# A change to a kernel

A Trainium2 kernel in raw Bass. Each change is traced through the code before it is run; then its result is given, and at the end why.

## The inputs

From the reference program:

~~~python
kernel_name = 'mk_seq_postln_d1_jaxref_r8_3904c6'
_drawn_inputs = setup_inputs
def setup_inputs(seed: int=0):
    np.random.seed(seed)
    _w = jnp.asarray
    def _L0_attn_setup():
        import jax, jax.numpy as jnp
        import numpy as np
        D_MODEL, N_HEADS, BATCH, SEQ = (128, 16, 2, 256)
        def get_freqs(seq, n_dim):
            inv_freq = 1.0 / 10000.0 ** (jnp.arange(0, n_dim, 2, dtype=jnp.float32) / n_dim)
            pos = jnp.arange(seq, dtype=jnp.float32)
            return pos[:, None] * inv_freq[None, :]
        def rope(x, freq):
            cos = jnp.cos(freq)[None, :, None, :]
            sin = jnp.sin(freq)[None, :, None, :]
            x1, x2 = (x[..., ::2], x[..., 1::2])
            r1 = x1 * cos - x2 * sin
            r2 = x1 * sin + x2 * cos
            return jnp.stack([r1, r2], axis=-1).reshape(x.shape)
        key = jax.random.key(seed)
        ks = jax.random.split(key, 5)
        w_scale = 0.01
        return {'x': jax.random.normal(ks[0], (BATCH, SEQ, D_MODEL), dtype=jnp.float32), 'qw': jax.random.normal(ks[1], (D_MODEL, D_MODEL), dtype=jnp.float32) * w_scale, 'kw': jax.random.normal(ks[2], (D_MODEL, D_MODEL), dtype=jnp.float32) * w_scale, 'vw': jax.random.normal(ks[3], (D_MODEL, D_MODEL), dtype=jnp.float32) * w_scale, 'ow': jax.random.normal(ks[4], (D_MODEL, D_MODEL), dtype=jnp.float32) * w_scale}
    _L0_attn_in = _L0_attn_setup()
    def _L0_ffn_setup():
        import jax, jax.numpy as jnp
        import numpy as np
        B, S, D, F, E, K = (4, 256, 128, 512, 4, 2)
        key = jax.random.key(seed)
        k = jax.random.split(key, 6)
        x = jax.random.normal(k[0], (B, S, D), jnp.float32)
        router_w = jax.random.normal(k[1], (D, E), jnp.float32) * D ** (-0.5)
        router_b = jnp.zeros((E,), jnp.float32)
        w1 = jax.random.normal(k[2], (E, D, F), jnp.float32) * 0.02
        w3 = jax.random.normal(k[3], (E, D, F), jnp.float32) * 0.02
        w2 = jax.random.normal(k[4], (E, F, D), jnp.float32) * 0.02
        return {'x': x, 'router_w': router_w, 'router_b': router_b, 'w1': w1, 'w3': w3, 'w2': w2}
    _L0_ffn_in = _L0_ffn_setup()
    _d = {'L0_attn_x': _L0_attn_in['x'], 'L0_attn_qw': _L0_attn_in['qw'], 'L0_attn_kw': _L0_attn_in['kw'], 'L0_attn_vw': _L0_attn_in['vw'], 'L0_attn_ow': _L0_attn_in['ow'], 'L0_ffn_router_w': _L0_ffn_in['router_w'], 'L0_ffn_router_b': _L0_ffn_in['router_b'], 'L0_ffn_w1': _L0_ffn_in['w1'], 'L0_ffn_w3': _L0_ffn_in['w3'], 'L0_ffn_w2': _L0_ffn_in['w2']}
    _x0 = _d['L0_attn_x']
    _d['L0_attn_x'] = jax.random.normal(jax.random.fold_in(jax.random.key(seed), 1), (2, 1024, 128), dtype=_x0.dtype)
    del _x0
    return _d
def setup_inputs(seed=0):
    import zlib
    import numpy as np
    out = dict(_drawn_inputs(seed))
    spreads = {'L0_ffn_router_b': (0.0, 0.8)}
    factors = {'L0_attn_qw': 8.0,
     'L0_attn_kw': 8.0,
     'L0_attn_vw': 8.0,
     'L0_attn_ow': 8.0,
     'L0_ffn_router_w': 8.0,
     'L0_ffn_w1': 6.408,
     'L0_ffn_w3': 6.392,
     'L0_ffn_w2': 6.372}
    for name, (base, spread) in spreads.items():
        noise = np.random.default_rng([zlib.crc32(name.encode()), seed]).standard_normal(out[name].shape)
        drawn = base * np.exp(spread * noise) if base else spread * noise
        out[name] = jnp.asarray(drawn.astype(out[name].dtype))
    for name, factor in factors.items():
        out[name] = (out[name] * factor).astype(out[name].dtype)
    return out
~~~

## The kernel

This version passes the check below. Parts that the changes do not touch are left out, as marked.

~~~python
from contextlib import ExitStack
import numpy as np
import concourse.bass as bass
from concourse import mybir
F32 = mybir.dt.float32
F32R = mybir.dt.float32r
BF16 = mybir.dt.bfloat16
ALU = mybir.AluOpType
ACT = mybir.ActivationFunctionType
AX = mybir.AxisListType
P = 128
B, S, D = 2, 1024, 128
H = 16
DH = D // H
E, F = 4, 512
T = B * S
EPS = 1e-5
GH = 4
QD = P // GH
NG = H // GH
GROUPS = B * NG
CH = 512
NC = S // CH
CHUNKS = T // CH
TI = CH // P
NB = CH // QD
KT = S // P
QROWS = 3 * DH + 2
KROWS = 3 * DH
MASKED = -1e30
FT = F // P
UNITS = E * FT
S_UNITS = [(0, j, 0) for j in range(CH // QD)]
S_UNITS += [(1, j, half) for j in range(CH // QD, S // QD) for half in range(2)]
T_UNITS = [(c, kt, h) for c in range(NC) for kt in range(TI * (c + 1)) for h in range(GH)]
NS = len(S_UNITS)
NT = len(T_UNITS)
SEG_S = [sum(u[0] == c for u in S_UNITS) for c in range(NC)]
SEG_T = [sum(u[0] == c for u in T_UNITS) for c in range(NC)]
NPV = NT // GH
SB = 3
TB = 3
HB = 4
PB = 3
C_STEPS = 14
C_FROM, C_EVERY = 6, 3
PROJ_FIRST = 6
PROJ_AT = (4, 9, 13)
S_LATE, S_EARLY = 0, 2
# ... lines 50 to 54 left out
    def s_work(units):
        return sum(60 + min(CH, QD * (j + 1) - half * CH) for _, j, half in units)
    def t_work(units):
        return sum(60 + CH - P * max(0, kt - TI * c) for (c, kt, _), _ in units)
# ... lines 59 to 100 left out
PROLOGUE = stage_plan(True, False)
STEADY = stage_plan(True, True)
LAST = stage_plan(False, True)
SMALL_0 = sum(x[0] in ("MROWS", "NORM") for x in PROLOGUE)
SMALL = sum(x[0] in ("MROWS", "NORM") for x in STEADY)
PIECE = 3 * E * F // (GROUPS - 2)
assert NS % SB == 0 and NT % TB == 0 and NPV % PB == 0
W2_LAG = 3
EO_STEP = FT + W2_LAG
TR_STEP = EO_STEP + 1
Y_STEP = TR_STEP + 1
VAR_STEP = Y_STEP + UNITS - FT
RSTD_STEP = VAR_STEP + 1
Z_STEP = VAR_STEP + 2
HEAD = Z_STEP + 1 - UNITS
assert HEAD + C_STEPS <= HEAD + UNITS and Y_STEP + UNITS > Z_STEP
def transformer_block(nc, x_tok, x_feat, qw, kw, vw, ow, router_w, router_b, w_all,
# ... lines 118 to 120 left out
    with ctx:
        def sb(name, shape, dt=F32):
            return ctx.enter_context(nc.sbuf_tensor(name, shape, dt))
        def sem(name):
            return ctx.enter_context(nc.semaphore(name))
        bank = [ctx.enter_context(nc.psum_tensor(f"bank{i}", [P, CH], F32)) for i in range(8)]
        s_bank, t_bank, o_bank, small_bank = bank[0:3], bank[3:6], bank[6], bank[7]
        q_dram = nc.dram_tensor("q_scratch", (B * H, QROWS, S), F32).ap()
        k_dram = nc.dram_tensor("k_scratch", (B * H, QD, S), F32).ap()
        cos_sb, sin_sb = sb("cos_sb", [P, S]), sb("sin_sb", [P, S])
        ident = sb("ident", [P, P])
        mask_f = sb("mask_f", [P, QD])
        ident_b, mask_b = sb("ident_b", [P, P], BF16), sb("mask_b", [P, QD], BF16)
        tri = sb("tri", [P, 2, E * E])
        wqk = sb("wqk", [P, 4, D])
        wv, wo = sb("wv", [P, D]), sb("wo", [P, D])
        rw, rb = sb("rw", [P, E]), sb("rb", [P, E])
        xT = sb("xT", [P, T])
        x_res = sb("x_res", [P, T // P, D])
        w_raw = sb("w_raw", [P, PIECE])
        w_hi, w_lo = sb("w_hi", [P, 3 * E * F], F32R), sb("w_lo", [P, 3 * E * F], F32R)
        by_cos, by_sin = sb("by_cos", [P, 2, CH]), sb("by_sin", [P, 2, CH])
        roped = sb("roped", [P, 2, CH])
        rope_hi, rope_lo = sb("rope_hi", [P, 2, CH]), sb("rope_lo", [P, 2, CH])
        q_op = [sb(f"q_op{u}", [P, S // QD, GH, QD], F32R) for u in range(2)]
        k_op = [sb(f"k_op{u}", [P, S], F32R) for u in range(2)]
        v_op = [sb(f"v_op{u}", [P, KT, GH, QD]) for u in range(2)]
        num = sb("num", [P, PB, GH, CH])
        maxima = sb("maxima", [P, 2, S // QD])
        neg_max = [sb(f"neg_max{c}", [P, 2 * CH // QD]) for c in range(NC)]
        max_rows = [sb(f"max_rows{c}", [2 * CH // QD, P]) for c in range(NC)]
        o_sb = [sb(f"o_sb{c}", [P, CH]) for c in range(NC)]
        rden = sb("rden", [P, TI, GH])
        merged = sb("merged", [P, GROUPS + 1, S // P, QD])
        v_tok = sb("v_tok", [P, T // P, D])
        mg_w, mg_t, x1_w, x1_tw = (sb(n, [P, CH]) for n in ("mg_w", "mg_t", "x1_w", "x1_tw"))
        resid = sb("resid", [P, CH])
        x1 = xT[:, :].rearrange("p (t d) -> p t d", d=D)
        flat = [q_op[u][:, :, :, :].rearrange("p j h q -> p (j h q)") for u in range(2)]
        x1_hi, x1_lo = flat[0][:, 0:T], flat[0][:, T:2 * T]
        stats, mv = sb("stats", [P, TI, 6]), sb("mv", [P, TI, 2])
        veps, rstd, minus_half = sb("veps", [P, TI]), sb("rstd", [P, TI]), sb("minus_half", [P, TI])
        logits = sb("logits", [P, TI, E])
        gt, ge = sb("gt", [P, TI, E, E]), sb("ge", [P, TI, E, E])
        rank, chosen = sb("rank", [P, TI, E]), sb("chosen", [P, TI, E])
        top, gate_w, second = sb("top", [P, TI]), sb("gate_w", [P, TI, E]), sb("second", [P, TI])
        gates = sb("gates", [P, T // P, E])
        hid_hi, hid_lo = (flat[1][:, i * HB * CH:(i + 1) * HB * CH].rearrange("p (n t) -> p n t", n=HB)
                          for i in range(2))
        hid, silu_sb, eo_sb = num[:, 0, :, :], num[:, 1, 0:2, :], num[:, 1, 2:4, :]
        y_sb, z_sb = (num[:, 2, i, :].rearrange("p (i d) -> p i d", i=TI) for i in range(2))
        ld_proj, ld_v, ld_tab, ld_res, ld_small = (sem(n) for n in (
            "ld_proj", "ld_v", "ld_tab", "ld_res", "ld_small"))
        ld_x = [sem(f"ld_x{ch}") for ch in range(CHUNKS)]
        ld_w = sem("ld_w")
        zeros_stored = sem("zeros_stored")
        ops_filled = sem("ops_filled")
        q_loaded = [[sem(f"q_loaded{u}{c}") for c in range(NC)] for u in range(2)]
        k_loaded = [[sem(f"k_loaded{u}{c}") for c in range(NC)] for u in range(2)]
        v_laid = [sem(f"v_laid{u}") for u in range(2)]
        rot_ready, proj_ready, turned, roped_ready, hi_ready, lo_ready = (sem(n) for n in (
            "rot_ready", "proj_ready", "turned", "roped_ready", "hi_ready", "lo_ready"))
        hilo_stored = [sem(f"hilo_stored{i}") for i in range(2)]
        v_proj, v_cleared, v_copied = (sem(n) for n in ("v_proj", "v_cleared", "v_copied"))
        s_ready, s_reduced = sem("s_ready"), sem("s_reduced")
        t_ready, t_exped = sem("t_ready"), sem("t_exped")
        masked, pv_done, o_copied = sem("masked"), sem("pv_done"), sem("o_copied")
        max_split, small_ready, small_read = sem("max_split"), sem("small_ready"), sem("small_read")
        rows_loaded = [sem(f"rows_loaded{c}") for c in range(NC)]
        dve_step, dve_turn, pool_turn = sem("dve_step"), sem("dve_turn"), sem("pool_turn")
        w_split, w_hi_done, small_cast = sem("w_split"), sem("w_hi_done"), sem("small_cast")
        c_mg, c_mgt, c_mgs, c_y, c_var, c_rstd, c_x1, c_x1t, c_hi, c_log, c_lo, c_tanh, c_store, c_top = (
            sem(n) for n in ("c_mg", "c_mgt", "c_mgs", "c_y", "c_var", "c_rstd", "c_x1", "c_x1t",
                             "c_hi", "c_log", "c_lo", "c_tanh", "c_store", "c_top"))
        c_done = sem("c_done")
        f_ab, f_silu, f_hid, f_hi, f_lo, f_eo, f_tr, f_y = (sem(n) for n in (
            "f_ab", "f_silu", "f_hid", "f_hi", "f_lo", "f_eo", "f_tr", "f_y"))
        f_w2 = sem("f_w2")
        c_step, f_step = sem("c_step"), sem("f_step")
        f_var, f_rstd, f_z = sem("f_var"), sem("f_rstd"), sem("f_z")
        out_stored = sem("out_stored")
        block = ctx.enter_context(nc.Block())
        @block.sync
        def _(sp):
            sp.sem_inc(out_stored, 16)
            for w, i in ((qw, 0), (kw, 2)):
                sp.dma_start(wqk[:, i, :], w).then_inc(ld_proj, 16)
            for ch in range(CHUNKS):
                sp.dma_start(xT[:, ch * CH:(ch + 1) * CH], x_feat[:, ch * CH:(ch + 1) * CH]).then_inc(ld_x[ch], 16)
                if ch == 0:
                    sp.dma_start(cos_sb[:, :], cos_t).then_inc(ld_tab, 16)
                    sp.dma_start(sin_sb[:, :], sin_t).then_inc(ld_tab, 16)
                    sp.dma_start(wv[:, :], vw).then_inc(ld_v, 16)
            for dst, src in ((ident[:, :], ident_d), (mask_f[:, :], mask_d)):
                sp.dma_start(dst, src).then_inc(ld_small, 16)
            sp.wait_ge(ops_filled, 1)
            sp.dma_start(q_dram[:, KROWS:QROWS, :],
                         flat[0][0:B * H * 2, 0:S].bitcast(F32))\
                .then_inc(zeros_stored, 16)
            sp.wait_ge(ops_filled, 2)
            for b in range(B):
                sp.dma_start(k_dram[b * H:(b + 1) * H, KROWS:QD, :], k_op[0][:, :].bitcast(F32))\
                    .then_inc(zeros_stored, 16)
            def load_q(n, u, c):
                for h in range(GH):
                    sp.dma_start(q_op[u][h * QD:h * QD + QROWS, c * NB:(c + 1) * NB, h, :].bitcast(F32),
                                 q_dram[bass.ds(n * GH + h, 1), :, c * CH:(c + 1) * CH]
                                 .rearrange("g r t -> (g r) t")).then_inc(q_loaded[u][c], 16)
            def load_k(n, u, c):
                sp.dma_start(k_op[u][:, c * CH:(c + 1) * CH].bitcast(F32),
                             k_dram[bass.ds(n * GH, GH), :, c * CH:(c + 1) * CH]
                             .rearrange("g r t -> (g r) t")).then_inc(k_loaded[u][c], 16)
            def store(n):
                ch, is_k = divmod(n, 2)
                b, c = divmod(ch, NC)
                cols = slice(c * CH, (c + 1) * CH)
                heads = slice(b * H, (b + 1) * H)
                dram = k_dram if is_k else q_dram
                hi_at, lo_at = ((0, 2), 1) if is_k else ((0, 1), 2)
                sp.wait_ge(hi_ready, n + 1)
                for r in hi_at:
                    sp.dma_start(dram[heads, r * DH:(r + 1) * DH, cols],
                                 rope_hi[:, n % 2, :])\
                        .then_inc(hilo_stored[n % 2], 16)
                sp.wait_ge(lo_ready, n + 1)
                sp.dma_start(dram[heads, lo_at * DH:(lo_at + 1) * DH, cols],
                             rope_lo[:, n % 2, :])\
                    .then_inc(hilo_stored[n % 2], 16)
            def stored(chunks):
                for i in range(2):
                    sp.wait_ge(hilo_stored[i], 3 * 16 * chunks)
            for n in range(2 * NC):
                store(n)
                if n == 2 * NC - 2:
                    sp.wait_ge(zeros_stored, 16 * (1 + B))
                    stored(1)
                    load_q(0, 0, 0)
                    load_k(0, 0, 0)
# ... lines 259 to 272 left out
            def stage(plan, s, u, small, load=False):
                n = s - 1
                v = 1 - u
                for step in plan:
# ... lines 277 to 290 left out
                    if step == ("T", 1, TI, 0, 0):
                        sp.wait_ge(t_ready, NT * n + SEG_T[0] + TI * GH)
                        load_k(s + 1, v, 0)
                        sp.wait_ge(w_split, 1 + n)
                        sp.dma_start(w_raw[:, :], w_all[:, bass.ds(n * PIECE, PIECE)]).then_inc(ld_w, 16)
                    if step == ("END",):
                        sp.wait_ge(t_ready, NT * n + NT)
# ... lines 298 to 305 left out
            with sp.Fori(0, CHUNKS) as ch:
                sp.wait_ge(f_z, 1 + ch + 1)
                sp.dma_start(out[bass.ds(ch * CH, CH), :].rearrange("(t p) d -> p t d", p=P), z_sb[:, :, :])\
                    .then_inc(out_stored, 16)
            sp.wait_ge(out_stored, 16 * CHUNKS + 16)
        @block.gpsimd
        def _(pool):
# ... lines 313 to 325 left out
            def lay_v(g, b, u):
                pool.tensor_copy(v_op[u][:, :, :, 0:DH],
                                 v_tok[:, bass.ds(b * KT, KT), bass.ds(g * GH * DH, GH * DH)]
                                 .rearrange("p k (h d) -> p k h d", h=GH)).then_inc(v_laid[u], 1)
            def stage(plan, n, u, split=False):
                for step in plan:
# ... lines 332 to 348 left out
                    if split and step == ("T", 0, 0, GH - 1, 1):
                        pool.wait_ge(w_hi_done, n + 1)
                        pool.tensor_tensor(w_lo[:, bass.ds(n * PIECE, PIECE)], w_raw[:, :],
                                           w_hi[:, bass.ds(n * PIECE, PIECE)].bitcast(F32), ALU.subtract)\
                            .then_inc(w_split, 1)
            pool.wait_ge(v_cleared, 4)
# ... lines 355 to 361 left out
            def between(ch, r, first=False):
                if r == 2:
                    pool.wait_ge(c_var, ch + 1)
                    pool.tensor_tensor(rstd[:, :], veps[:, :], minus_half[:, :], ALU.pow).then_inc(c_rstd, 1)
            def experts(ch, n):
                if 1 <= n <= UNITS:
                    m = n - 1
                    pool.wait_ge(f_hi, ch * UNITS + m + 1)
                    pool.wait_ge(f_w2, ch * UNITS + m + 1)
                    pool.tensor_tensor(hid_lo[:, m % HB, :], hid[:, m % HB, :], hid_hi[:, m % HB, :].bitcast(F32),
                                       ALU.subtract).then_inc(f_lo, 1)
                if n == RSTD_STEP:
                    pool.wait_ge(f_var, ch + 1)
                    pool.tensor_tensor(rstd[:, :], veps[:, :], minus_half[:, :], ALU.pow).then_inc(f_rstd, 1)
# ... lines 376 to 388 left out
        def _(act):
            for credit in (c_hi, c_mgs, c_store, o_copied):
                act.sem_inc(credit, 1)
            act.wait_ge(ld_proj, 32)
            for i in (0, 2):
                pair = wqk[:, i, :].rearrange("p (n two) -> p n two", two=2)
                turn = wqk[:, i + 1, :].rearrange("p (n two) -> p n two", two=2)
                act.activation(turn[:, :, 0], pair[:, :, 1], ACT.Copy, scale=-1.0)
                act.activation(turn[:, :, 1], pair[:, :, 0], ACT.Copy).then_inc(rot_ready, 1)
            for n in range(2 * CHUNKS):
                if n == 4:
                    act.wait_ge(ld_small, 16 * 2)
                    act.activation(ident_b[:, :], ident[:, :], ACT.Copy).then_inc(small_cast, 1)
                    act.activation(mask_b[:, :], mask_f[:, :], ACT.Copy).then_inc(small_cast, 1)
                if n % 2 == 1:
                    ch = n // 2
                    act.wait_ge(v_proj, ch + 1)
                    act.activation(v_tok[:, ch * TI:(ch + 1) * TI, :].rearrange("p k d -> p (k d)"),
                                   bank[3][:, :], ACT.Copy).then_inc(v_copied, 1)
                act.wait_ge(roped_ready, n + 1)
                if n >= 2:
                    act.wait_ge(hilo_stored[n % 2], 3 * 16 * (n // 2))
                act.activation(rope_hi[:, n % 2, :].bitcast(F32R), roped[:, n % 2, :], ACT.Copy)\
                    .then_inc(hi_ready, 1)
            act.sem_inc(t_exped, TB)
            def stage(plan, n, split=False):
                scale = float(DH) ** -0.5
                for step in plan:
                    if split and step == ("T", 0, 0, 0, 1):
                        act.wait_ge(ld_w, (n + 1) * 16)
                        act.activation(w_hi[:, bass.ds(n * PIECE, PIECE)], w_raw[:, :], ACT.Copy)\
                            .then_inc(w_hi_done, 1)
                    if step[0] == "T":
                        _, c, kt, h, ahead = step
                        k = NT * ahead + T_UNITS.index((c, kt, h))
                        off = P * max(0, kt - TI * c)
                        t = k // GH
                        act.wait_ge(t_ready, NT * n + k + 1)
                        if h == 0:
                            act.wait_ge(pv_done, NPV * n + t + 1)
                        act.activation(num[:, t % PB, h, off:CH], t_bank[k % TB][:, off:CH], ACT.Exp, scale=scale)\
                            .then_inc(t_exped, 1)
                    if step[0] == "OCOPY":
                        c = step[1]
                        act.wait_ge(pv_done, PB + NPV * n + (TI if c == 0 else NPV))
                        act.wait_ge(small_ready, SMALL_0 + SMALL * n + (2 if c == NC - 1 else 0))
                        act.activation(o_sb[c][:, :], o_bank[:, :], ACT.Copy).then_inc(o_copied, 1)
                    if step[0] == "C":
                        between(0, 0, 0, step[1], first=True)
            stage(PROLOGUE, -1)
            with act.Fori(0, GROUPS // 2 - 1) as i:
                stage(STEADY, i * 2, split=True)
                stage(STEADY, i * 2 + 1, split=True)
            stage(STEADY, GROUPS - 2)
            def between(ch, b, c, r, first=False):
                turns = bank[0] if first else bank[7]
                if r == 0:
                    act.wait_ge(small_read, SMALL_0 + (GROUPS - first) * SMALL)
                    act.wait_ge(c_mgt, 1 + ch)
                    act.activation(mg_w[:, :].rearrange("p (i g r) -> p i g r", i=TI, g=NG),
                                   merged[:, bass.ds(b * NG + 1, NG), bass.ds(c * TI, TI), :]
                                   .rearrange("p g i r -> p i g r"), ACT.Copy).then_inc(c_mg, 1)
                if r == 1:
                    act.wait_ge(c_mgt, 1 + ch + 1)
                    act.wait_ge(c_y, 1 + ch)
                    act.activation(mg_t[:, :], turns[:, :], ACT.Copy).then_inc(c_mgs, 1)
                if r == 6:
                    act.wait_ge(c_x1t, 1 + ch + 1)
                    act.wait_ge(c_log, 1 + ch)
                    act.wait_ge(c_lo, 1 + ch)
                    act.activation(x1_hi[:, bass.ds(ch * CH, CH)], turns[:, :], ACT.Copy)
                    act.activation(x1_tw[:, :], turns[:, :], ACT.Copy).then_inc(c_hi, 1)
                    act.wait_ge(c_x1, 1 + ch + 1)
                    act.activation(x1[:, bass.ds(ch * TI, TI), :].rearrange("p i d -> p (i d)"), x1_w[:, :], ACT.Copy)\
                        .then_inc(c_store, 1)
                if r == 11:
                    act.wait_ge(c_top, 1 + ch + 1)
                    act.wait_ge(c_done, ch * 2 + 1)
                    act.activation(gate_w[:, :, :], logits[:, :, :], ACT.Tanh).then_inc(c_tanh, 1)
            def experts_hi(ch, n):
                if 1 <= n <= UNITS:
                    m = n - 1
                    act.wait_ge(f_hid, ch * UNITS + m + 1 + 2)
                    act.wait_ge(f_w2, ch * UNITS + m + 1)
                    act.activation(hid_hi[:, m % HB, :], hid[:, m % HB, :], ACT.Copy).then_inc(f_hi, 1)
                if n >= EO_STEP and (n - EO_STEP) % FT == 0 and n < EO_STEP + UNITS:
                    e = (n - EO_STEP) // FT
                    act.wait_ge(f_w2, ch * UNITS + (FT * (e + 1) + HB))
                    act.wait_ge(f_tr, ch * E + e + 1)
                    act.activation(eo_sb[:, e % 2, :], bank[4 + e % 2][:, :], ACT.Copy).then_inc(f_eo, 1)
            def experts_silu(ch, n):
                if n < UNITS:
                    act.wait_ge(f_ab, ch * UNITS + n + 1)
                    act.wait_ge(f_hid, ch * UNITS + n + 1)
                    act.activation(silu_sb[:, n % 2, :], bank[2 * (n % 2)][:, :], ACT.Silu).then_inc(f_silu, 1)
            stage(LAST, GROUPS - 1)
            act.sem_inc(f_eo, 2)
            for n in range(HEAD):
                experts_hi(0, n)
                experts_silu(0, n)
            with act.Fori(0, CHUNKS - 1) as i:
                for n in range(HEAD, HEAD + UNITS):
                    experts_hi(i, n)
                    if n >= UNITS:
                        experts_hi(i + 1, n - UNITS)
                    between(i + 1, (i + 1) // NC, (i + 1) % NC, n - HEAD)
                    experts_silu(i, n)
                    if n >= UNITS:
                        experts_silu(i + 1, n - UNITS)
            for n in range(HEAD, Z_STEP + 1):
                experts_hi(CHUNKS - 1, n)
                experts_silu(CHUNKS - 1, n)
        @block.vector
        def _(dve):
            for credit in (c_lo, c_done, c_x1, c_top, f_y, f_z):
                dve.sem_inc(credit, 1)
            steps = [0]
            def step_done(ins, looped=None):
                steps[0] += 1
                ins.then_inc(dve_step, 1)
                dve.wait_ge(dve_step, steps[0])
            dve.sem_inc(s_reduced, SB)
            dve.sem_inc(f_hid, 2)
            dve.sem_inc(f_lo, HB)
            for u in range(2):
                dve.memset(v_op[u][:, :, :, :], 0.0).then_inc(v_cleared, 1)
            dve.wait_ge(v_cleared, 2)
            for u in range(2):
                dve.memset(v_op[u][:, :, :, DH:DH + 1], 1.0).then_inc(v_cleared, 1)
            dve.wait_ge(ld_tab, 32)
            def split_rope(n):
                dve.wait_ge(hi_ready, n + 1)
                if n >= 2:
                    dve.wait_ge(hilo_stored[n % 2], 3 * 16 * (n // 2))
                dve.tensor_tensor(rope_lo[:, n % 2, :].bitcast(F32R), roped[:, n % 2, :], rope_hi[:, n % 2, :],
                                  ALU.subtract).then_inc(lo_ready, 1)
# ... lines 525 to 552 left out
            def stage(plan, s, chain, small):
                done = 0
                for step in plan:
# ... lines 556 to 569 left out
                            chain = chain + 2
                    if step[0] == "P":
                        rotate(step[1])
                    if step[0] == "MROWS":
                        _, c, use = step
                        dve.wait_ge(small_ready, small + use + 1)
                        dve.tensor_copy(max_rows[c][:, :], small_bank[0:2 * CH // QD, 0:P]).then_inc(small_read, 1)
                    if step[0] == "NORM":
                        _, c, use = step
                        slot = s - 1 if c == NC - 1 and use < SMALL - 1 else s
                        view = small_bank[:, :].rearrange("p (i h r) -> p i h r", i=TI, h=GH)
                        dve.wait_ge(small_ready, small + use + 1)
                        dve.reciprocal(rden[:, :, :], view[:, :, :, DH]).then_inc(dve_step, 1)
                        dve.wait_ge(dve_step, chain + 1)
                        chain = chain + 1
                        dve.tensor_tensor(
                            merged[:, bass.ds(slot, 1), c * TI:(c + 1) * TI, :]
                            .rearrange("p g i (h d) -> p (g i) h d", h=GH),
                            view[:, :, :, 0:DH], rden[:, :, :].unsqueeze(3).broadcast_to([P, TI, GH, DH]),
                            ALU.mult).then_inc(small_read, 1)
                    if step[0] == "C":
                        between(0, step[1], first=True)
            CHAIN_0, CHAIN = 3, 3 + NC
            base = steps[0]
            stage(PROLOGUE, 0, base, 0)
            with dve.Fori(0, GROUPS // 2 - 1) as i:
                for u in range(2):
                    stage(STEADY, i * 2 + (1 + u), i * (2 * CHAIN) + (base + CHAIN_0 + u * CHAIN),
                          i * (2 * SMALL) + (SMALL_0 + u * SMALL))
            stage(STEADY, GROUPS - 1, base + CHAIN_0 + (GROUPS - 2) * CHAIN, SMALL_0 + (GROUPS - 2) * SMALL)
            last_base = base + CHAIN_0 + (GROUPS - 1) * CHAIN
            def variance(src, step_sem, chain, var_sem):
                for i in range(TI):
                    dve.bn_stats(stats[:, i, :], src(i)).then_inc(step_sem, 1)
                for i in range(TI):
                    dve.wait_ge(step_sem, chain + (i + 1))
                    dve.sem_inc(dve_turn, 1)
                    dve.bn_aggr(mv[:, i, :], stats[:, i, :]).then_inc(step_sem, 1)
                dve.wait_ge(step_sem, chain + 2 * TI)
                dve.tensor_scalar(veps[:, :], mv[:, :, 1], EPS, None, ALU.add).then_inc(var_sem, 1)
            def normalise(src, dst, done_sem):
                for i in range(TI):
                    ins = dve.tensor_scalar(dst(i), src(i), mv[:, i, 0:1], rstd[:, i:i + 1], ALU.subtract, ALU.mult)
                ins.then_inc(done_sem, 1)
            def between(ch, r, first=False):
                C_CHAIN = 1 + 2 * TI + 12
                turns = bank[0] if first else bank[7]
                def then(ins, k):
                    ins.then_inc(c_step, 1)
                    dve.wait_ge(c_step, ch * C_CHAIN + k)
                k = 1 + 2 * TI
                if r == 1:
                    dve.wait_ge(c_y, 1 + ch + 1)
                    then(dve.tensor_tensor(resid[:, :], turns[:, :],
                                           x_res[:, bass.ds(ch * TI, TI), :].rearrange("p i d -> p (i d)"), ALU.add), 1)
                    variance(lambda i: resid[:, i * D:(i + 1) * D], c_step, ch * C_CHAIN + 1, c_var)
                if r == 4:
                    dve.wait_ge(c_x1t, 1 + ch)
                    dve.wait_ge(c_store, 1 + ch)
                    dve.wait_ge(c_rstd, ch + 1)
                    normalise(lambda i: resid[:, i * D:(i + 1) * D], lambda i: x1_w[:, i * D:(i + 1) * D], c_x1)
                if r == 6:
                    dve.wait_ge(c_hi, 1 + ch + 1)
                    dve.tensor_tensor(x1_lo[:, bass.ds(ch * CH, CH)], x1_tw[:, :],
                                      x1_hi[:, bass.ds(ch * CH, CH)].bitcast(F32), ALU.subtract).then_inc(c_lo, 1)
                a = logits[:, :, :].unsqueeze(2).broadcast_to([P, TI, E, E])
                z = logits[:, :, :].unsqueeze(3).broadcast_to([P, TI, E, E])
                upper = tri[:, 0:1, :].broadcast_to([P, TI, E * E])
                lower = tri[:, 1:2, :].broadcast_to([P, TI, E * E])
                gt_f, ge_f = (m[:, :, :, :].rearrange("p i e j -> p i (e j)") for m in (gt, ge))
                if r == 9:
                    dve.wait_ge(c_log, 1 + ch + 1)
                    then(dve.tensor_tensor(logits[:, :, :], turns[:, 0:TI * E].rearrange("p (i e) -> p i e", i=TI),
                                           rb[:, :].unsqueeze(1).broadcast_to([P, TI, E]), ALU.add), k + 1)
                    then(dve.tensor_tensor(gt[:, :, :, :], a, z, ALU.is_gt), k + 2)
                    then(dve.tensor_tensor(ge[:, :, :, :], a, z, ALU.is_ge), k + 3)
                    then(dve.tensor_tensor(gt_f, gt_f, upper, ALU.mult), k + 4)
                if r == 10:
                    then(dve.tensor_tensor(ge_f, ge_f, lower, ALU.mult), k + 5)
                    then(dve.tensor_tensor(gt_f, gt_f, ge_f, ALU.add), k + 6)
                    then(dve.tensor_reduce(rank[:, :, :], gt[:, :, :, :], AX.X, ALU.add), k + 7)
                    then(dve.tensor_reduce(top[:, :], logits[:, :, :], AX.X, ALU.max), k + 8)
                    then(dve.tensor_scalar(chosen[:, :, :], rank[:, :, :], 1.5, None, ALU.is_lt), k + 9)
                    then(dve.tensor_tensor(logits[:, :, :], logits[:, :, :],
                                           top[:, :].unsqueeze(2).broadcast_to([P, TI, E]), ALU.subtract), k + 10)
                    then(dve.tensor_tensor(gate_w[:, :, :], logits[:, :, :], chosen[:, :, :], ALU.mult), k + 11)
                    then(dve.tensor_reduce(second[:, :], gate_w[:, :, :], AX.X, ALU.add), k + 12)
                    dve.scalar_tensor_tensor(logits[:, :, :], second[:, :].unsqueeze(2).broadcast_to([P, TI, E]), -0.5,
                                             logits[:, :, :], ALU.mult, ALU.add).then_inc(c_top, 1)
                if r == C_STEPS - 1:
                    dve.wait_ge(c_tanh, ch + 1)
                    dve.tensor_scalar(gate_w[:, :, :], gate_w[:, :, :], 0.5, 0.5, ALU.mult, ALU.add)\
                        .then_inc(c_done, 1)
                    dve.wait_ge(c_done, 1 + 2 * ch + 1)
                    dve.tensor_tensor(gates[:, bass.ds(ch * TI, TI), :], gate_w[:, :, :], chosen[:, :, :],
                                      ALU.mult).then_inc(c_done, 1)
                    dve.wait_ge(c_done, 1 + 2 * ch + 2)
            def experts(ch, n):
                if n < UNITS:
                    dve.wait_ge(f_silu, ch * UNITS + n + 1)
                    dve.wait_ge(f_lo, ch * UNITS + n + 1)
                    dve.tensor_tensor(hid[:, n % HB, :], bank[2 * (n % 2) + 1][:, :], silu_sb[:, n % 2, :],
                                      ALU.mult).then_inc(f_hid, 1)
                if n >= Y_STEP and (n - Y_STEP) % FT == 0 and n < Y_STEP + UNITS:
                    e = (n - Y_STEP) // FT
                    dve.wait_ge(f_tr, ch * E + e + 1 + 2)
                    dve.wait_ge(f_y, 1 + ch * E + e)
                    if e == 0:
                        dve.wait_ge(f_z, ch + 1)
                        dve.wait_ge(c_store, 1 + ch + 1)
                    for i in range(TI):
                        before = y_sb[:, i, :] if e else \
                            x1[:, bass.ds(ch * TI + i, 1), :].rearrange("p i d -> p (i d)")
                        ins = dve.scalar_tensor_tensor(
                            y_sb[:, i, :], bank[6][:, i * D:(i + 1) * D],
                            gates[:, bass.ds(ch * TI + i, 1), e:e + 1].rearrange("p i e -> p (i e)"),
                            before, ALU.mult, ALU.add)
                    ins.then_inc(f_y, 1)
                if n == VAR_STEP:
                    dve.wait_ge(f_y, 1 + ch * E + E)
                    variance(lambda i: y_sb[:, i, :], f_step, ch * (2 * TI), f_var)
                if n == Z_STEP:
                    dve.wait_ge(out_stored, ch * 16 + 16)
                    dve.wait_ge(f_rstd, ch + 1)
                    normalise(lambda i: y_sb[:, i, :], lambda i: z_sb[:, i, :], f_z)
            dve.wait_ge(ld_small, 16 * 6)
            dve.wait_ge(ld_res, 16)
# ... lines 697 to 708 left out
        def _(pe):
# ... lines 710 to 740 left out
                def once(semaphore, value, key):
                    if key not in seen:
                        seen.add(key)
                        pe.wait_ge(semaphore, value)
# ... lines 745 to 772 left out
                        pe.matmul(t_bank[k % TB][:, off:CH].rearrange("p (j q) -> p j q", q=QD),
                                  k_op[w][:, kt * P:(kt + 1) * P],
                                  q_op[w][:, c * NB + off // QD:(c + 1) * NB, h, :], start=True, stop=True)\
                            .then_inc(t_ready, 1)
                    if step[0] == "PV":
                        _, c, kt = step
                        t = kt + (TI if c > 0 else 0)
                        off = P * max(0, kt - TI * c)
                        once(v_laid[v], turn_v, "v")
                        if kt == 0:
                            pe.wait_ge(o_copied, 1 + NC * n + c)
                        pe.wait_ge(t_exped, TB + NT * n + GH * (t + 1))
                        if kt >= TI * c:
                            pe.wait_ge(masked, NC * TI * n + kt + 1)
                        for h in range(GH):
                            ins = pe.matmul(o_bank[h * QD:(h + 1) * QD, off:CH], v_op[v][:, kt, h, :],
                                            num[:, t % PB, h, off:CH], start=kt == 0, stop=kt == TI * (c + 1) - 1,
                                            tile_position=(0, h * QD))
                        ins.then_inc(pv_done, 1)
                    if step[0] == "MROWS":
                        _, c, use = step
                        g = s if (c == 0 or plan is PROLOGUE) else n
                        pe.wait_ge(max_split, NC * g + c + 1)
                        pe.wait_ge(small_read, small + use)
                        pe.transpose(small_bank[0:2 * CH // QD, 0:P], neg_max[c][:, :], ident[:, :])\
                            .then_inc(small_ready, 1)
                    if step[0] == "NORM":
                        _, c, use = step
                        mine = c == 0 or use == SMALL - 1
                        pe.wait_ge(o_copied, 1 + NC * n + ((c + 1) if mine else 0))
                        pe.wait_ge(small_read, small + use)
                        for i in range(TI):
                            ins = pe.transpose(small_bank[:, i * P:(i + 1) * P], o_sb[c][:, i * P:(i + 1) * P],
                                               ident[:, :])
                        ins.then_inc(small_ready, 1)
                    if step[0] == "C":
                        between(0, step[1], first=True)
            stage(PROLOGUE, 0, 0, 1, 0, 0)
            pe.wait_ge(ops_filled, 5)
            with pe.Fori(0, GROUPS // 2 - 1) as i:
                stage(STEADY, i * 2 + 1, 1, i + 1, i + 1, i * (2 * SMALL) + SMALL_0)
                stage(STEADY, i * 2 + 2, 0, i + 2, i + 1, i * (2 * SMALL) + (SMALL_0 + SMALL))
            stage(STEADY, GROUPS - 1, 1, GROUPS // 2, GROUPS // 2, SMALL_0 + (GROUPS - 2) * SMALL)
            def between(ch, r, first=False):
                turns = bank[0] if first else bank[7]
                if r == 0:
                    pe.wait_ge(c_mg, ch + 1)
                    pe.wait_ge(c_top, 1 + ch)
                    for i in range(TI):
                        ins = pe.transpose(turns[:, i * P:(i + 1) * P], mg_w[:, i * P:(i + 1) * P], ident[:, :])
                    ins.then_inc(c_mgt, 1)
                if r == 1:
                    pe.wait_ge(c_mgs, 1 + ch + 1)
                    for i in range(TI):
                        ins = pe.matmul(turns[:, i * D:(i + 1) * D], mg_t[:, i * P:(i + 1) * P], wo[:, :],
                                        start=True, stop=True)
                    ins.then_inc(c_y, 1)
                if r == 5:
                    pe.wait_ge(c_x1, 1 + ch + 1)
                    for i in range(TI):
                        ins = pe.transpose(turns[:, i * P:(i + 1) * P], x1_w[:, i * P:(i + 1) * P], ident[:, :])
                    ins.then_inc(c_x1t, 1)
                if r == 8:
                    pe.wait_ge(c_hi, 1 + ch + 1)
                    for i in range(TI):
                        ins = pe.matmul(turns[:, i * E:(i + 1) * E], x1_tw[:, i * P:(i + 1) * P], rw[:, :],
                                        start=True, stop=True)
                    ins.then_inc(c_log, 1)
            def experts(ch, n):
                if n < UNITS:
                    if n == 0:
                        pe.wait_ge(c_lo, 1 + ch + 1)
                    pe.wait_ge(f_hid, ch * UNITS + n + 1)
                    for w in range(2):
                        at = slice(w * E * F + n * P, w * E * F + (n + 1) * P)
                        for k, (ws, xs) in enumerate(((w_hi, x1_hi), (w_hi, x1_lo), (w_lo, x1_hi))):
                            ins = pe.matmul(bank[2 * (n % 2) + w][:, :], ws[:, at], xs[:, bass.ds(ch * CH, CH)],
                                            start=k == 0, stop=k == 2)
                    ins.then_inc(f_ab, 1)
                if W2_LAG <= n < UNITS + W2_LAG:
                    m = n - W2_LAG
                    e, f = divmod(m, FT)
                    if f == 0:
                        pe.wait_ge(f_eo, ch * E + e + 1)
                    pe.wait_ge(f_lo, ch * UNITS + m + 1 + HB)
                    at = slice(2 * E * F + m * P, 2 * E * F + (m + 1) * P)
                    for k, (ws, hs) in enumerate(((w_hi, hid_hi), (w_hi, hid_lo), (w_lo, hid_hi))):
                        ins = pe.matmul(bank[4 + e % 2][:, :], ws[:, at], hs[:, m % HB, :],
                                        start=f == 0 and k == 0, stop=f == FT - 1 and k == 2)
                    ins.then_inc(f_w2, 1)
                if n >= TR_STEP and (n - TR_STEP) % FT == 0 and n < TR_STEP + UNITS:
                    e = (n - TR_STEP) // FT
                    pe.wait_ge(f_eo, ch * E + e + 1 + 2)
                    pe.wait_ge(f_y, 1 + ch * E + e)
                    for i in range(TI):
                        ins = pe.transpose(bank[6][:, i * P:(i + 1) * P], eo_sb[:, e % 2, i * P:(i + 1) * P],
                                           ident[:, :])
                    ins.then_inc(f_tr, 1)
            pe.wait_ge(s_reduced, SB + NS * GROUPS)
            pe.wait_ge(w_split, 1 + GROUPS - 2)
            pe.wait_ge(ld_small, 16 * 6)
            stage(LAST, GROUPS, 0, 0, GROUPS // 2, SMALL_0 + (GROUPS - 1) * SMALL)
            pe.wait_ge(c_top, 2)
            pe.sem_inc(f_w2, HB)
            pe.sem_inc(f_tr, 2)
            for n in range(HEAD):
                experts(0, n)
            pe.wait_ge(small_read, SMALL_0 + GROUPS * SMALL)
            with pe.Fori(0, CHUNKS - 1) as i:
                for n in range(HEAD, HEAD + UNITS):
                    if n >= UNITS:
                        experts(i + 1, n - UNITS)
                    experts(i, n)
                    between(i + 1, n - HEAD)
            for n in range(HEAD, Z_STEP + 1):
                experts(CHUNKS - 1, n)
def kernel(**inputs):
    import concourse.bacc as bacc
    from concourse.bass_utils import run_bass_kernel_spmd
    x = np.ascontiguousarray(inputs["L0_attn_x"])
    tokens = x.reshape(T, D)
    w1 = inputs["L0_ffn_w1"].transpose(1, 0, 2).reshape(D, E * F)
    w3 = inputs["L0_ffn_w3"].transpose(1, 0, 2).reshape(D, E * F)
    w2 = inputs["L0_ffn_w2"].reshape(E * FT, P, D).transpose(1, 0, 2).reshape(P, E * F)
    inv_freq = np.float32(1.0) / np.float32(10000.0) ** (np.arange(0, DH, 2, dtype=np.float32) / np.float32(DH))
    freq = (np.arange(S, dtype=np.float32)[:, None] * inv_freq[None, :]).astype(np.float32)
    row = (np.arange(D) % DH) // 2
# ... lines 900 to 912 left out
    args = [nc.dram_tensor(f"in_{n}", a.shape, mybir.dt.from_np(a.dtype), kind="ExternalInput").ap()
            for n, a in arrays.items()]
    out = nc.dram_tensor("out_tokens", (T, D), F32, kind="ExternalOutput").ap()
# ... lines 916 to 919 left out
~~~

## The check

Each version is built for the chip and then run in the instruction-level simulator with its race detector on. The run must end, and the outputs must be finite and agree with the reference within bounds. A version can fail by a data race, a semaphore race, a deadlock, NaN or inf, wrong values, a read of memory that it has not written, or a refusal by the build. The simulator fills memory that was never written with NaN and refuses most reads of bytes that still belong to an earlier tile.

## Change 1, to the kernel above

~~~diff
--- before.py
+++ after.py
@@ -192,7 +192,7 @@
         c_mg, c_mgt, c_mgs, c_y, c_var, c_rstd, c_x1, c_x1t, c_hi, c_log, c_lo, c_tanh, c_store, c_top = (
             sem(n) for n in ("c_mg", "c_mgt", "c_mgs", "c_y", "c_var", "c_rstd", "c_x1", "c_x1t",
                              "c_hi", "c_log", "c_lo", "c_tanh", "c_store", "c_top"))
-        c_done = sem("c_done")
+        c_done, c_x1s = sem("c_done"), sem("c_x1s")
         f_ab, f_silu, f_hid, f_hi, f_lo, f_eo, f_tr, f_y = (sem(n) for n in (
             "f_ab", "f_silu", "f_hid", "f_hi", "f_lo", "f_eo", "f_tr", "f_y"))
         f_w2 = sem("f_w2")
@@ -454,10 +454,12 @@
                     act.activation(mg_t[:, :], turns[:, :], ACT.Copy).then_inc(c_mgs, 1)
                 if r == 6:
                     act.wait_ge(c_x1t, 1 + ch + 1)
+                    act.activation(x1_hi[:, bass.ds(ch * CH, CH)], turns[:, :], ACT.Copy).then_inc(c_hi, 1)
+                if r == 7:
                     act.wait_ge(c_log, 1 + ch)
-                    act.wait_ge(c_lo, 1 + ch)
-                    act.activation(x1_hi[:, bass.ds(ch * CH, CH)], turns[:, :], ACT.Copy)
-                    act.activation(x1_tw[:, :], turns[:, :], ACT.Copy).then_inc(c_hi, 1)
+                    act.wait_ge(c_lo, 1 + ch + 1)
+                    act.activation(x1_tw[:, :], turns[:, :], ACT.Copy).then_inc(c_x1s, 1)
+                if r == 8:
                     act.wait_ge(c_x1, 1 + ch + 1)
                     act.activation(x1[:, bass.ds(ch * TI, TI), :].rearrange("p i d -> p (i d)"), x1_w[:, :], ACT.Copy)\
                         .then_inc(c_store, 1)
@@ -630,7 +632,7 @@
                     normalise(lambda i: resid[:, i * D:(i + 1) * D], lambda i: x1_w[:, i * D:(i + 1) * D], c_x1)
                 if r == 6:
                     dve.wait_ge(c_hi, 1 + ch + 1)
-                    dve.tensor_tensor(x1_lo[:, bass.ds(ch * CH, CH)], x1_tw[:, :],
+                    dve.tensor_tensor(x1_lo[:, bass.ds(ch * CH, CH)], turns[:, :],
                                       x1_hi[:, bass.ds(ch * CH, CH)].bitcast(F32), ALU.subtract).then_inc(c_lo, 1)
                 a = logits[:, :, :].unsqueeze(2).broadcast_to([P, TI, E, E])
                 z = logits[:, :, :].unsqueeze(3).broadcast_to([P, TI, E, E])
@@ -833,7 +835,7 @@
                         ins = pe.transpose(turns[:, i * P:(i + 1) * P], x1_w[:, i * P:(i + 1) * P], ident[:, :])
                     ins.then_inc(c_x1t, 1)
                 if r == 8:
-                    pe.wait_ge(c_hi, 1 + ch + 1)
+                    pe.wait_ge(c_x1s, ch + 1)
                     for i in range(TI):
                         ins = pe.matmul(turns[:, i * E:(i + 1) * E], x1_tw[:, i * P:(i + 1) * P], rw[:, :],
                                         start=True, stop=True)
~~~

### Trace

1. The diff, in order.
 - Hunk 1 adds a semaphore `c_x1s` and no memory.
 - Hunk 2 splits ACT's r == 6. r6 now waits `c_x1t`, writes `x1_hi`, and raises `c_hi`. r7 waits `c_log` 1+ch and `c_lo` 1+ch+1, writes `x1_tw`, and raises `c_x1s`. r8 waits `c_x1`, writes `x1`, and raises `c_store`.
 - Hunk 3: DVE's r6 takes its minuend from `turns` (bank 0 for the first chunk, bank 7 later) instead of from `x1_tw`.
 - Hunk 4: PE's r8 waits `c_x1s` ch+1 instead of `c_hi` 1+ch+1.

2. `c_x1s` counts. No credit is given: ACT's opening credits are `(c_hi, c_mgs, c_store, o_copied)`. Chunk 0 raises it to 1, and PE waits for 0+1. In the loop CHUNKS = 4, so i = 0, 1, 2 give ch = 1, 2, 3. ACT raises it to 2, 3, 4 and PE waits for 2, 3, 4. Only ACT increments it, always by an engine instruction in a strict FIFO, so no second source can meet the wait. The printed declarations come to roughly eighty to ninety semaphores, under the 256 on the core, of which some are reserved.

3. `c_hi` counts. Credit 1, then one increment per chunk as before, now on the `x1_hi` write itself. DVE waits 1+ch+1: 2 for chunk 0, 3 for chunk 1, 5 for chunk 3. The increment therefore fires on completion of exactly the write DVE reads. No printed wait on `c_hi` expects `x1_tw` any more, since PE's was moved.

4. Does DVE see the transposed data in `turns`? PE r5 writes four transposes and raises `c_x1t` on the last; PE matmuls complete in order. ACT r6 waits `c_x1t` 1+ch+1, then raises `c_hi`, and DVE waits on that. The chain PE → ACT → DVE orders the PSUM read after the write, although DVE has no direct wait on this chunk's `c_x1t` (its r4 wait is only 1+ch). The transitive edge suffices.

5. Can two engines meet in one bank? The Trainium skill's PSUM page says that ACT and DVE reads of one bank and quadrant collide, reads against reads included. Accesses to `turns` for chunk 0 (bank 0) run as follows: ACT's `x1_hi` read completes before `c_hi`; DVE's read follows and completes before `c_lo` reaches 2; ACT r7 waits `c_lo` 1+0+1 = 2, then reads for `x1_tw`. PE r8 waits `c_x1s` 1, so its logits matmul comes after all three. For chunk 2 in bank 7, `c_lo` must be 4 (credit, chunks 0, 1, 2), so an old increment cannot release ACT. The old form `1 + ch` would have allowed an overlap; the new `wait_ge(c_lo, 1 + ch + 1)` forbids it.

6. Who else touches the bank between r5 and r8? Later uses of bank 7 by `between` are r9's DVE read after `c_log`, then the next chunk's r0 transpose after `c_top` 1+ch. Experts use banks 0 to 6. While the first chunk uses bank 0, PE's experts have not begun: `experts(0, n)` comes after `stage(LAST...)` and `pe.wait_ge(c_top, 2)`, and chunk 0's `c_top` follows DVE's r6 and r9. The T banks are 3 to 5, `o_bank` is 6 and `small_bank` is 7. The S matmuls on bank 0 were drained by `s_reduced, SB + NS * GROUPS`. Nothing meets the new read.

7. Is the new operand legal? DVE `tensor_tensor` takes one input from PSUM ([P, 512] fp32, one bank) and one from SBUF ([P, 512] bitcast to F32), both from partition 0. The limit of one PSUM tensor input holds. The output `x1_lo` stays F32R in SBUF. `turns` is assigned at the head of DVE's `between`, so the name exists. Values are unchanged: `x1_tw` was a plain copy of the same bank.

8. Removed waits in front of `x1_hi`: `c_log` 1+ch and `c_lo` 1+ch. What did they protect? `x1_tw` was overwritten after PE's previous logits matmul (`c_log`) and after DVE's previous read (`c_lo`). `x1_hi` goes to columns ch*512 to ch*512+511, a fresh slice each chunk, so the previous chunk's readers are elsewhere. The slice lies in `q_op[0]`, 32*4*32 = 4096 columns, exactly 2T. Its last score reads are by PE before the r5 transpose in program order, and `c_x1t` certifies that transpose. No exposed overwrite remains.

9. Overwrite of `x1_tw` at r7. Its only remaining reader is PE's r8 matmul, since DVE no longer reads it. `c_log` 1+ch stays in front of the write: for chunk 1 it demands 2, which chunk 0's matmul supplies in addition to a credit. That credit is not printed, but the earlier wait had the same value at chunk 0 and had to be met there. PE's r8 reads after `c_x1s`, which sits on the write itself.

10. `x1` store moved to r8. ACT reads `x1_w` after `c_x1`. DVE's next r4 waits `c_store` 1+ch before rewriting `x1_w`, so moving later remains guarded. The reader of `x1` waits `c_store` 1+ch+1 at expert step Y_STEP.

11. Deadlock by hand. W2_LAG 3 gives EO_STEP 7, TR_STEP 8, Y_STEP 9, VAR_STEP 21, Z_STEP 23, HEAD 8. In the loop r6, r7, r8 fall at n = 14, 15, 16. ACT at n = 14 raises `c_hi`, then does silu 14. DVE at n = 14, in either order of experts and `between`, needs only silu 14 and `c_hi`, both issued without waiting on `c_lo`. ACT at n = 15 runs `experts_hi` (needs `f_hid` of unit 14, and W2 of unit 11, which PE issues at n = 14), then waits `c_lo`; DVE has it from n = 14. PE at n = 16 runs `experts(i+1, 0)` waiting `c_lo`, also given, then the older unit, then r8 on `c_x1s` from ACT n = 15. DVE r9 at n = 17 follows. `c_store` appears at n = 16, while `y_sb` for chunk i+1 first asks for it at n = 9 of the next trip. For i = 2 the epilogue starts at n = 8, again afterwards. No cycle.

12. First chunk inside LAST. `stage_plan` is left out, so it is not visible that ("C", 7) is emitted there; r3, r7 and r12 previously had no work. The constants C_STEPS = 14 with one start and one interval, and the assert on HEAD + C_STEPS, point to every r being present, but this is unseen. If present, each engine walks the same plan: ACT C7 depends on DVE C6, which depends on ACT C6, all backward. DVE's intervening NORM or MROWS work depends on earlier PE and ACT steps. DVE's left-out loop body likewise needs only to keep calling `between` by r, as it did for r6.

13. Expert inputs. PE `experts(ch, 0)` waits `c_lo` 1+ch+1 and reads both `x1_hi` and `x1_lo`. DVE's `c_lo` follows `c_hi`, now on the `x1_hi` write itself, so both halves are covered.

14. Weighing. No printed line yields a fault. The riskiest new access is DVE's read of `turns` beside ACT's two reads of the same bank. It is closed by `c_hi` before it and `act.wait_ge(c_lo, 1 + ch + 1)` after it, and PE's overwrite is closed by `c_x1s`. The remaining doubt is the unseen plan. The forecast is that the version passes.

Verdict before the run: it passes the check (chance of passing: 93 in 100).

### Result

The version passed the check.

## Why change 1 passed

A near version failed with a data race:

~~~text
PsumBankConflict: PSUM bank conflict (core 0): Activation READ(bank0) and the earlier DVE READ(bank0) both use PSUM bank 0, partitions 0-31, and nothing orders them: the earlier instruction is DVE instruction #513 and engine Activation is only synchronized with DVE instructions through #512.
Prior Instruction I-4786 : DVE TensorTensor wait:S[c_hi]>=2 out=[dt.float32r@q_op0_set+2048:[[4096, 128], [1, 512]]] in=[dt.float32@bank0_set:[[512, 128], [1, 512]], dt.float32@q_op0_set:[[4096, 128], [1, 512]]] op=AluOpType.subtract  update:S[c_lo]++1
[cut]
~~~

From that version to this one:

~~~diff
--- before.py
+++ after.py
@@ -458,4 +458,5 @@
                 if r == 7:
                     act.wait_ge(c_log, 1 + ch)
+                    act.wait_ge(c_lo, 1 + ch + 1)
                     act.activation(x1_tw[:, :], turns[:, :], ACT.Copy).then_inc(c_x1s, 1)
                 if r == 8:
@@ -836,5 +837,4 @@
                 if r == 8:
                     pe.wait_ge(c_x1s, ch + 1)
-                    pe.wait_ge(c_lo, 1 + ch + 1)
                     for i in range(TI):
                         ins = pe.matmul(turns[:, i * E:(i + 1) * E], x1_tw[:, i * P:(i + 1) * P], rw[:, :],
~~~

The easiest place to break is `turns`, which PE, ACT and now also DVE's r6 use from r5 to r8. DVE's r6 subtract reads that bank directly, and ACT reads it before and after: for `x1_hi` in r6 and for `x1_tw` in r7. The PSUM skill page gives the deciding rule: two engines may not access one bank and quadrant at once, reads against reads included.

The first pair is ordered by `c_hi`, raised by the `x1_hi` write, on which DVE waits at `1 + ch + 1`. The second is ordered by `act.wait_ge(c_lo, 1 + ch + 1)`, ahead of the `x1_tw` copy. PE's r8 matmul into the bank waits for `c_x1s`, which ACT raises after both.

The near version had the `c_lo` wait on PE in r8 instead. That protected only the overwrite. The message names DVE #513, the subtract reading bank 0 that raises `c_lo`, and an Activation read of bank 0, with Activation synchronized only through DVE #512. The Activation instruction is not printed; the wait that removed the fault stands directly in front of the r7 copy to `x1_tw`, which points to that copy. Moving the wait to ACT orders that pair and, through `c_x1s`, still orders PE. In the kernel before the change, DVE read `x1_tw` in SBUF, so no such pair existed.

On a chip. No chip run of this version is shown, and a pass in the simulator leaves that open.

The trace in hindsight. The forecast was right. Step 5 decided it, setting out the order of ACT, DVE, ACT and PE on the bank, and naming the wait that the near version lacks. Step 11 has one false detail: DVE at n = 14 does not need "only silu 14 and `c_hi`". Its unit 14 also waits for `f_lo` at `ch * UNITS + 15`. With HB = 4 credits that needs 11 increments in chunk 0, units 0 to 10, and the Pool engine does unit 10 at n = 11, without waiting for this chunk's `c_lo`. The absence of a cycle stands. Step 9 inferred an unprinted `c_log` credit, and step 12 rested on the left-out `stage_plan`. The completed run settles in the simulator that the credit suffices and that the first chunk gets its r7 work.

To carry over. When a vector read is moved from an SBUF copy to the PSUM bank itself, check that every other engine's read of that bank, not just the next overwrite, is ordered with it on both sides.
